# Attention stage: running sums regrouped from four quarters to two halves, the two exponentials merged, and semaphores thinned

A Trainium2 kernel in raw Bass, reviewed for correctness before it was run.

## The reference

~~~python
import numpy as np
import jax
import jax.numpy as jnp
def _softmax(x, axis=-1):
    return jax.nn.softmax(x, axis=axis)
def _gelu(x):
    return jax.nn.gelu(x, approximate=True)
def _silu(x):
    return jax.nn.silu(x)
def _sigmoid(x):
    return jax.nn.sigmoid(x)
def _layernorm(x, axis=-1, eps=1e-05):
    m = jnp.mean(x, axis=axis, keepdims=True)
    v = jnp.var(x, axis=axis, keepdims=True)
    return (x - m) / jnp.sqrt(v + eps)
def _scatter_add(tgt, idx, src, axis=0):
    return tgt.at[idx].add(src)
def _segment_sum(src, seg, n):
    return jax.ops.segment_sum(src, seg, n)
kernel_name = 'mk_gnn_preln_d2_gnn_r8_5284cc'
def setup_inputs(seed: int=0):
    np.random.seed(seed)
    _w = jnp.asarray
    def _rec_inputs():
        import jax
        import jax.numpy as jnp
        _gk = jax.random.key(seed)
        x = -0.0003713 + 1 * jax.random.normal(jax.random.fold_in(_gk, 1), (12500, 256), jnp.float32)
        src = jax.random.randint(jax.random.fold_in(_gk, 2), (200000,), 0, 12500, jnp.int32)
        dst = jnp.minimum((12500 * jax.random.uniform(jax.random.fold_in(_gk, 3), (200000,)) ** 2.0).astype(jnp.int32), 99999)
        _o = jnp.argsort(dst, stable=True)
        src = src[_o]
        dst = dst[_o]
        edge_attr_96 = -4.21973e-05 + 0.999841 * jax.random.normal(jax.random.fold_in(_gk, 12), (200000, 96), jnp.float32)
        return (x, src, dst, edge_attr_96)
    x, src, dst, edge_attr_96 = _rec_inputs()
    def _L0_gnn_setup():
        import jax, jax.numpy as jnp
        import numpy as np
        N_NODES = 6250
        N_EDGES = 100000
        EDGE_F = 96
        NODE_F = 256
        GLOB_F = 64
        HIDDEN = 1024
        N_GRAPHS = 8
        MLP_IN = NODE_F + 3 * EDGE_F + GLOB_F
        key = jax.random.key(seed)
        ks = jax.random.split(key, 9)
        x = jax.random.normal(ks[0], (N_NODES, NODE_F), dtype=jnp.float32)
        edge_attr = jax.random.normal(ks[1], (N_EDGES, EDGE_F), dtype=jnp.float32)
        u = jax.random.normal(ks[2], (N_GRAPHS, GLOB_F), dtype=jnp.float32)
        W1 = jax.random.normal(ks[3], (MLP_IN, HIDDEN), dtype=jnp.float32) * (1.0 / np.sqrt(MLP_IN))
        b1 = jax.random.normal(ks[4], (HIDDEN,), dtype=jnp.float32) * 0.01
        W2 = jax.random.normal(ks[5], (HIDDEN, NODE_F), dtype=jnp.float32) * (1.0 / np.sqrt(HIDDEN))
        b2 = jax.random.normal(ks[6], (NODE_F,), dtype=jnp.float32) * 0.01
        edge_index = jax.random.randint(ks[7], (2, N_EDGES), 0, N_NODES, dtype=jnp.int64 if jax.config.jax_enable_x64 else jnp.int32)
        batch = jnp.sort(jax.random.randint(ks[8], (N_NODES,), 0, N_GRAPHS, dtype=jnp.int32))
        return {'x': x, 'edge_attr': edge_attr, 'u': u, 'W1': W1, 'b1': b1, 'W2': W2, 'b2': b2, 'edge_index': edge_index, 'batch': batch}
    _L0_gnn_all = _L0_gnn_setup()
    _L0_gnn_in = {k: v for k, v in _L0_gnn_all.items() if k in ('u', 'W1', 'b1', 'W2', 'b2')}
    del _L0_gnn_all
    def _L1_gnn_setup():
        import jax, jax.numpy as jnp
        import numpy as np
        N = 6250
        E = 100000
        IN = 256
        HID = 64
        HEADS = 4
        OUT = 256
        NEG_SLOPE = 0.2
        def _gat_layer(x, src, dst, W, a_src, a_dst, b, heads, concat):
            n = x.shape[0]
            h = (x @ W).reshape(n, heads, -1)
            al_s = jnp.einsum('nhf,hf->nh', h, a_src)
            al_d = jnp.einsum('nhf,hf->nh', h, a_dst)
            e = jax.nn.leaky_relu(al_s[src] + al_d[dst], NEG_SLOPE)
            m = jax.lax.stop_gradient(jax.ops.segment_max(e, dst, num_segments=n))
            ex = jnp.exp(e - m[dst])
            denom = jax.ops.segment_sum(ex, dst, num_segments=n)
            alpha = ex / (denom[dst] + 1e-16)
            out = jax.ops.segment_sum(h[src] * alpha[:, :, None], dst, num_segments=n)
            out = out.reshape(n, -1) if concat else out.mean(axis=1)
            return out + b
        key = jax.random.key(seed)
        ks = jax.random.split(key, 12)
        s = 0.1
        return {'x': jax.random.normal(ks[0], (N, IN), jnp.float32), 'edge_index': jax.random.randint(ks[1], (2, E), 0, N, dtype=jnp.int32), 'W1': jax.random.normal(ks[2], (IN, HEADS * HID), jnp.float32) * s, 'att_src1': jax.random.normal(ks[3], (HEADS, HID), jnp.float32) * s, 'att_dst1': jax.random.normal(ks[4], (HEADS, HID), jnp.float32) * s, 'b1': jnp.zeros((HEADS * HID,), jnp.float32), 'W2': jax.random.normal(ks[5], (HEADS * HID, OUT), jnp.float32) * s, 'att_src2': jax.random.normal(ks[6], (1, OUT), jnp.float32) * s, 'att_dst2': jax.random.normal(ks[7], (1, OUT), jnp.float32) * s, 'b2': jnp.zeros((OUT,), jnp.float32)}
    _L1_gnn_all = _L1_gnn_setup()
    _L1_gnn_in = {k: v for k, v in _L1_gnn_all.items() if k in ('W1', 'att_src1', 'att_dst1', 'b1', 'W2', 'att_src2', 'att_dst2', 'b2')}
    del _L1_gnn_all
    return {'x': x, 'src': src, 'dst': dst, 'edge_attr_96': edge_attr_96, 'L0_gnn_u': _L0_gnn_in['u'], 'L0_gnn_W1': _L0_gnn_in['W1'], 'L0_gnn_b1': _L0_gnn_in['b1'], 'L0_gnn_W2': _L0_gnn_in['W2'], 'L0_gnn_b2': _L0_gnn_in['b2'], 'L1_gnn_W1': _L1_gnn_in['W1'], 'L1_gnn_att_src1': _L1_gnn_in['att_src1'], 'L1_gnn_att_dst1': _L1_gnn_in['att_dst1'], 'L1_gnn_b1': _L1_gnn_in['b1'], 'L1_gnn_W2': _L1_gnn_in['W2'], 'L1_gnn_att_src2': _L1_gnn_in['att_src2'], 'L1_gnn_att_dst2': _L1_gnn_in['att_dst2'], 'L1_gnn_b2': _L1_gnn_in['b2']}
def reference(x, src, dst, edge_attr_96, L0_gnn_u, L0_gnn_W1, L0_gnn_b1, L0_gnn_W2, L0_gnn_b2, L1_gnn_W1, L1_gnn_att_src1, L1_gnn_att_dst1, L1_gnn_b1, L1_gnn_W2, L1_gnn_att_src2, L1_gnn_att_dst2, L1_gnn_b2):
    import jax
    import jax.numpy as jnp
    def _L0_gnn_ref(x, edge_attr, u, W1, b1, W2, b2, edge_index, batch):
        import jax, jax.numpy as jnp
        import numpy as np
        N_NODES = 6250
        N_EDGES = 100000
        EDGE_F = 96
        NODE_F = 256
        GLOB_F = 64
        HIDDEN = 1024
        N_GRAPHS = 8
        MLP_IN = NODE_F + 3 * EDGE_F + GLOB_F
        col = edge_index[1]
        n = x.shape[0]
        out1 = jax.ops.segment_sum(edge_attr, col, num_segments=n)
        cnt = jax.ops.segment_sum(jnp.ones((edge_attr.shape[0], 1), edge_attr.dtype), col, num_segments=n)
        out2 = jax.ops.segment_max(edge_attr, col, num_segments=n)
        out2 = jnp.where(cnt > 0, out2, jnp.zeros_like(out2))
        out3 = out1 / jnp.maximum(cnt, 1.0)
        h = jnp.concatenate([x, out1, out2, out3, u[batch]], axis=1)
        h = jax.nn.relu(h @ W1 + b1) @ W2 + b2
        return h + x
    def _L1_gnn_ref(x, edge_index, W1, att_src1, att_dst1, b1, W2, att_src2, att_dst2, b2):
        import jax, jax.numpy as jnp
        import numpy as np
        N = 6250
        E = 100000
        IN = 256
        HID = 64
        HEADS = 4
        OUT = 256
        NEG_SLOPE = 0.2
        def _gat_layer(x, src, dst, W, a_src, a_dst, b, heads, concat):
            n = x.shape[0]
            h = (x @ W).reshape(n, heads, -1)
            al_s = jnp.einsum('nhf,hf->nh', h, a_src)
            al_d = jnp.einsum('nhf,hf->nh', h, a_dst)
            e = jax.nn.leaky_relu(al_s[src] + al_d[dst], NEG_SLOPE)
            m = jax.lax.stop_gradient(jax.ops.segment_max(e, dst, num_segments=n))
            ex = jnp.exp(e - m[dst])
            denom = jax.ops.segment_sum(ex, dst, num_segments=n)
            alpha = ex / (denom[dst] + 1e-16)
            out = jax.ops.segment_sum(h[src] * alpha[:, :, None], dst, num_segments=n)
            out = out.reshape(n, -1) if concat else out.mean(axis=1)
            return out + b
        n = x.shape[0]
        loop = jnp.arange(n, dtype=edge_index.dtype)
        ei = jnp.concatenate([edge_index, jnp.stack([loop, loop])], axis=1)
        src, dst = (ei[0], ei[1])
        h = _gat_layer(x, src, dst, W1, att_src1, att_dst1, b1, HEADS, True)
        h = jax.nn.elu(h)
        out = _gat_layer(h, src, dst, W2, att_src2, att_dst2, b2, 1, False)
        return out
    edge_index = jnp.stack([src, dst])
    batch0 = jnp.zeros((12500,), jnp.int32)
    h = jnp.maximum(_layernorm(x, axis=-1), 0.0)
    x = x + _L0_gnn_ref(h, edge_attr_96, L0_gnn_u, L0_gnn_W1, L0_gnn_b1, L0_gnn_W2, L0_gnn_b2, edge_index, batch0)
    h = jnp.maximum(_layernorm(x, axis=-1), 0.0)
    x = x + _L1_gnn_ref(h, edge_index, L1_gnn_W1, L1_gnn_att_src1, L1_gnn_att_dst1, L1_gnn_b1, L1_gnn_W2, L1_gnn_att_src2, L1_gnn_att_dst2, L1_gnn_b2)
    return x
_drawn_inputs = setup_inputs
def setup_inputs(seed=0):
    import zlib
    import numpy as np
    out = dict(_drawn_inputs(seed))
    spreads = {'L1_gnn_b1': (0.0, 0.1), 'L1_gnn_b2': (0.0, 0.1)}
    factors = {'L0_gnn_b1': 8.0, 'L0_gnn_b2': 8.0, 'L1_gnn_att_dst1': 3.874, 'L1_gnn_att_dst2': 5.247}
    for name, (base, spread) in spreads.items():
        noise = np.random.default_rng([zlib.crc32(name.encode()), seed]).standard_normal(out[name].shape)
        drawn = base * np.exp(spread * noise) if base else spread * noise
        out[name] = jnp.asarray(drawn.astype(out[name].dtype))
    for name, factor in factors.items():
        out[name] = (out[name] * factor).astype(out[name].dtype)
    return out
~~~

## The kernel before

This version passed the check below.

Parts that the change does not touch are left out, as marked.

~~~python
import numpy as np
from contextlib import ExitStack, contextmanager
import concourse.bass as bass
from concourse import mybir
F32 = mybir.dt.float32
BF16 = mybir.dt.bfloat16
I32 = mybir.dt.int32
ALU = mybir.AluOpType
ACT = mybir.ActivationFunctionType
AX = mybir.AxisListType
P = 128
XF = 256
EF = 96
BIG = 1e30
LN_EPS = 1e-5
PAD_NODE = 1 << 20
GROUP = 23
SLOTS = 3
PARTS = 4
PD = XF // PARTS
class Shapes:
    def __init__(self, nodes, edges):
        self.N, self.E = nodes, edges
        self.NT = -(-nodes // (14 * P)) * 14
        self.NP = self.NT * P
        self.ET = -(-edges // (32 * P)) * 32
        self.EP = self.ET * P
        self.EA = -(-edges // (GROUP * P)) * GROUP
        self.EAP = self.EA * P
# ... lines 30 to 36 left out
def stage(nc, tag):
    used = []
    def sem(name):
        used.append(nc.alloc_semaphore(f"{tag}_{name}"))
# ... lines 41 to 45 left out
class Chain:
    def __init__(self, eng, sem):
        self.eng, self.sem, self.n = eng, sem, 0
    def mark(self, ins):
        ins.then_inc(self.sem, 1)
        self.n += 1
        return self.n
    def wait(self):
        self.eng.wait_ge(self.sem, self.n)
    def __call__(self, ins):
        self.mark(ins)
        self.wait()
def attention(nc, s, layer, H, keep, dr, io):
    EA = s.EA
    W = XF + 2 * H
    V = XF + H
    D = XF // H
    HP = H * P
    groups = s.groups
    last = groups[-1]
    table, rows_out, first = dr[f"table{layer}"], dr[f"sums{layer}"], dr[f"first{layer}"]
    with stage(nc, f"attention{layer}") as (c, sem):
        sb = lambda n, sh, dt=F32: c.enter_context(nc.sbuf_tensor(f"{n}{layer}", sh, dt))
        pb = lambda n, size=512: c.enter_context(nc.psum_tensor(f"{n}{layer}", [P, size], F32))
        rows = sb("rows_", [P, SLOTS, GROUP, W])
        ad = sb("ad_", [P, EA, H])
        own = sb("own_", [P, W])
        z = sb("z_", [P, GROUP, H])
        zm = sb("zm_", [P, GROUP, H])
        fa = sb("fa_", [P, H])
        fade = sb("fade_", [P, H])
        carried_w = sb("carried_w_", [P, H])
        totals = sb("totals_", [P, PARTS, PD, 1 + GROUP])
        mask = sb("mask_", [P, 2, PD, 1 + GROUP])
        diag = sb("diag_", [P, H, P])
        flows = sb("flows_", [P, H, P])
        flowsT = sb("flowsT_", [P, H, P])
        top = sb("top_", [P, H])
        new = sb("new_", [P, H])
        old = sb("old_", [P, H])
        fix = sb("fix_", [P, W])
        turned = [pb(f"turned{i}_", 3 * 512) for i in range(2)]
        pB, pT = pb("pB_"), pb("pT_")
        pO = turned[0][:, 0:512]
        leaky = pB[:, 0:GROUP * H].rearrange("p (k h) -> p k h", h=H)
        fw = pB[:, P:P + H * GROUP].rearrange("p (h k) -> p h k", h=H)
        weights = pT[:, 0:GROUP * H].rearrange("p (k h) -> p k h", h=H)
        spare = rows[:, SLOTS - 1, :, :].rearrange("p k w -> p (k w)")
        nat, nat_prev = spare[:, 0:EA].bitcast(I32), spare[:, EA:2 * EA].bitcast(I32)
        lead, small = spare[:, 2 * EA:3 * EA], spare[:, 3 * EA:3 * EA + 4]
        lower = flows[:, 0, :]
        gath_in = [sem(f"gath_in{i}") for i in range(SLOTS)]
        stored = [sem(f"stored{i}") for i in range(SLOTS)]
        own_in, first_in, nat_in = sem("own_in"), sem("first_in"), sem("nat_in")
        ready, ends_ready, ends_spread, prepared = sem("ready"), sem("ends_ready"), sem("ends_spread"), sem("prepared")
        vec, zm_ready, fa_ready, w_ready, fade_ready = sem("vec_"), sem("zm_ready"), sem("fa_ready"), sem("w_ready"), sem("fade_ready")
        masked, moved, summed, rowed = sem("masked"), sem("moved"), sem("summed"), sem("rowed")
        tops_ready, tops_spread, fix_in, exponents, flows_ready = (sem(n) for n in ("tops_ready", "tops_spread", "fix_in", "exponents", "flows_ready"))
        flows_turned, flows_copied, carried, vec_t, fixed = (sem(n) for n in ("flows_turned", "flows_copied", "carried", "vec_t", "fixed"))
        block = c.enter_context(nc.Block())
        runs = lambda view: view.rearrange("(p e) -> p e", p=P)
        outv = rows_out.rearrange("(p e) f -> p (e f)", p=P)
        @block.sync
        def _(sp):
            if layer == 1:
                sp.dma_start(nat, runs(io["dst"][0:s.EAP])).then_inc(nat_in, 16)
                sp.dma_start(nat_prev, runs(io["dst_prev"][0:s.EAP])).then_inc(nat_in, 16)
            sp.wait_ge(keep["first_out"], 16 * s.NT * layer)
            sp.dma_start(ad[:, :, :].rearrange("p e h -> p (e h)"),
                         first[0:s.EAP, :].rearrange("(p e) h -> p (e h)", p=P)).then_inc(first_in, 16)
            for g in groups:
                sp.wait_ge(rowed, PARTS * (g.n + 1))
                sp.dma_start(outv[:, g.first * W:g.end * W],
                             rows[:, g.slot, :, :].rearrange("p k w -> p (k w)")).then_inc(stored[g.slot], 16)
        @block.gpsimd
        def _(p):
            p.indirect_dma_start(out=own[:, :], out_offset=None, in_=table,
                                 in_offset=bass.IndirectOffsetOnAxis(ap=keep["dst0"][:, 0:1], axis=0)).then_inc(own_in, 16)
            for g in groups:
                if layer == 1 and g.n == SLOTS - 1:
                    p.wait_ge(prepared, 1)
                if g.use:
                    p.wait_ge(stored[g.slot], 16 * g.use)
                    p.wait_ge(moved, g.n - SLOTS + 1)
                for k in range(GROUP):
                    e = g.first + k
                    p.indirect_dma_start(
                        out=rows[:, g.slot, k, :], out_offset=None, in_=table,
                        in_offset=bass.IndirectOffsetOnAxis(ap=keep["src"][:, e:e + 1], axis=0),
                    ).then_inc(gath_in[g.slot], 16)
            for i in range(SLOTS):
                p.wait_ge(stored[i], 16 * len(groups[i::SLOTS]))
            p.indirect_dma_start(out=fix[:, :], out_offset=None, in_=rows_out,
                                 in_offset=bass.IndirectOffsetOnAxis(ap=keep["head"][:, 0:1], axis=0)).then_inc(fix_in, 16)
# ... lines 140 to 143 left out
        def _(pe):
            if layer == 1:
                pe.wait_ge(ends_ready, 1)
                pe.matmul(pB[:, 0:P], keep["ones"][:, :], diag[:, 0, :], start=True, stop=True).then_inc(ends_spread, 1)
            pe.wait_ge(tops_ready, 1)
            pe.matmul(pB[:, 0:HP], keep["ones"][:, :], diag[:, :, :].rearrange("p h q -> p (h q)"),
                      start=True, stop=True).then_inc(tops_spread, 1)
            pe.wait_ge(flows_ready, 2)
            for h in range(H):
                mm = pe.transpose(pT[:, h * P:(h + 1) * P], flows[:, h, :], keep["ident"][:, :])
            mm.then_inc(flows_turned, 1)
            pe.wait_ge(flows_copied, 1)
            pe.wait_ge(rowed, PARTS * len(groups))
            ends = rows[:, last.slot, GROUP - 1, :]
            for h in range(H):
                pe.matmul(pO[:, h * D:(h + 1) * D], flowsT[:, h, :], ends[:, h * D:(h + 1) * D], start=True, stop=True,
                          skip_group_check=True)
                mm = pe.matmul(pO[:, XF + h:XF + h + 1], flowsT[:, h, :], ends[:, XF + h:XF + h + 1], start=True, stop=True,
                               skip_group_check=True)
            mm.then_inc(carried, 1)
        @block.scalar
        def _(a):
            def spread_mask(g):
                if g.n > 1:
                    a.wait_ge(summed, PARTS * (g.n - 1))
                held = keep["same"][:, g.first:g.end].unsqueeze(1).to_broadcast([P, PD, GROUP])
                a.activation(mask[:, g.n % 2, :, 1:], held, ACT.Copy).then_inc(masked, 1)
            if layer == 1:
                a.wait_ge(prepared, 1)
            spread_mask(groups[0])
            for g in groups:
                a.wait_ge(zm_ready, g.n + 1)
                a.activation(weights, zm[:, :, :], ACT.Exp).then_inc(w_ready, 1)
                if g.n:
                    a.wait_ge(fa_ready, g.n)
                    a.activation(fade[:, :], fa[:, :], ACT.Exp).then_inc(fade_ready, 1)
                if g is not last:
                    spread_mask(groups[g.n + 1])
                for q in range(PARTS):
                    a.wait_ge(summed, PARTS * g.n + q + 1)
                    a.activation(rows[:, g.slot, :, q * PD:(q + 1) * PD],
                                 totals[:, q, :, 1:].rearrange("p d k -> p k d"), ACT.Copy).then_inc(rowed, 1)
            a.wait_ge(exponents, 2)
            a.activation(flows[:, :, :], flows[:, :, :], ACT.Exp).then_inc(flows_ready, 1)
            a.activation(old[:, :], old[:, :], ACT.Exp).then_inc(flows_ready, 1)
            a.wait_ge(flows_turned, 1)
            a.activation(flowsT[:, :, :].rearrange("p h q -> p (h q)"), pT[:, 0:HP], ACT.Copy).then_inc(flows_copied, 1)
        @block.vector
        def _(v):
            link = Chain(v, vec)
            def prepare():
# ... lines 195 to 215 left out
            def destination_scores():
# ... lines 217 to 219 left out
                for h in range(H):
                    link(v.tensor_tensor_scan(ad[:, :, h], keep["same"][:, :], ad[:, :, h], 0.0, ALU.mult, ALU.add))
            def before(g):
                return rows[:, groups[g.n - 1].slot, GROUP - 1, :]
            def maxima(g):
                here, off = rows[:, g.slot, :, :], keep["off"]
                v.wait_ge(gath_in[g.slot], g.landed)
                link(v.tensor_tensor(z[:, :, :], here[:, :, XF:V], ad[:, g.first:g.end, :], ALU.add))
                link(v.scalar_tensor_tensor(out=leaky, in0=z[:, :, :], scalar=0.2, in1=z[:, :, :], op0=ALU.mult, op1=ALU.max))
                for h in range(H):
                    start = before(g)[:, V + h:V + h + 1] if g.n else -BIG
                    link.mark(v.tensor_tensor_scan(fw[:, h, :], off[:, g.first:g.end], leaky[:, :, h], start, ALU.add, ALU.max))
                link.wait()
                for h in range(H):
                    link.mark(v.tensor_tensor_scan(here[:, ::-1, V + h], off[:, g.first + 1:g.end + 1][:, ::-1],
                                                   fw[:, h, ::-1], -BIG, ALU.add, ALU.max))
                link.wait()
                v.tensor_tensor(zm[:, :, :], leaky, here[:, :, V:W], ALU.subtract).then_inc(zm_ready, 1)
                if g.n:
                    v.scalar_tensor_tensor(out=fa[:, :], in0=before(g)[:, V:W], scalar=off[:, g.first:g.first + 1],
                                           in1=here[:, 0, V:W], op0=ALU.add, op1=ALU.subtract).then_inc(fa_ready, 1)
            def sum_weights(g):
                here = rows[:, g.slot, :, :]
                v.wait_ge(w_ready, g.n + 1)
                if g.n:
                    v.wait_ge(fade_ready, g.n)
                    link(v.tensor_tensor(carried_w[:, :], before(g)[:, XF:V], fade[:, :], ALU.mult))
                    v.sem_inc(moved, 1)
                for h in range(H):
                    start = carried_w[:, h:h + 1] if g.n else 0.0
                    link.mark(v.tensor_tensor_scan(here[:, :, XF + h], keep["same"][:, g.first:g.end], weights[:, :, h],
                                                   start, ALU.mult, ALU.add))
            def turn(g, q):
                h = q * H // PARTS
                into = turned[q % 2][:, :].rearrange("p (d k) -> p d k", k=1 + GROUP)
                if g.n:
                    link.mark(v.tensor_scalar(into[:, :, 0], totals[:, q, :, GROUP], fade[:, h:h + 1], None, ALU.mult))
                else:
                    link.mark(v.memset(into[:, :, 0], 0.0))
                return link.mark(v.tensor_tensor(into[:, :, 1:].rearrange("p d k -> p k d"), rows[:, g.slot, :, q * PD:(q + 1) * PD],
                                                 weights[:, :, h:h + 1].to_broadcast([P, GROUP, PD]), ALU.mult))
            def add_up(g, q, at):
                v.wait_ge(vec, at)
                if not q:
                    v.wait_ge(masked, g.n + 1)
                if g.n:
                    v.wait_ge(rowed, PARTS * (g.n - 1) + q + 1)
                v.tensor_tensor_scan(totals[:, q, :, :].rearrange("p d k -> p (d k)"), mask[:, g.n % 2, :, :].rearrange("p d k -> p (d k)"),
                                     turned[q % 2][:, :], 0.0, ALU.mult, ALU.add).then_inc(summed, 1)
            def running_sums(g):
                ready_at = [turn(g, 0), turn(g, 1)]
                for q in range(PARTS):
                    add_up(g, q, ready_at[q])
                    if q + 2 < PARTS:
                        v.wait_ge(summed, PARTS * g.n + q + 1)
                        ready_at.append(turn(g, q + 2))
            if layer == 1:
                prepare()
            v.memset(mask[:, :, :, 0], 0.0)
            destination_scores()
            for g in groups:
                maxima(g)
                if g is last:
                    done = Chain(v, vec_t)
                    v.tensor_tensor(diag[:, :, :], keep["ident"][:, :].unsqueeze(1).to_broadcast([P, H, P]),
                                    rows[:, g.slot, GROUP - 1, V:W].unsqueeze(2).to_broadcast([P, H, P]), ALU.mult).then_inc(tops_ready, 1)
                sum_weights(g)
                running_sums(g)
            v.wait_ge(tops_spread, 1)
            done(v.tensor_tensor(flows[:, :, :], pB[:, 0:HP].rearrange("p (h q) -> p h q", h=H),
                                 keep["flow"][:, :].unsqueeze(1).to_broadcast([P, H, P]), ALU.add))
            done(v.tensor_reduce(top[:, :], flows[:, :, :], AX.X, ALU.max))
            v.wait_ge(fix_in, 16)
            done(v.tensor_tensor(new[:, :], fix[:, V:W], top[:, :], ALU.max))
            v.tensor_tensor(flows[:, :, :], flows[:, :, :], new[:, :].unsqueeze(2).to_broadcast([P, H, P]),
                            ALU.subtract).then_inc(exponents, 1)
            v.tensor_tensor(old[:, :], fix[:, V:W], new[:, :], ALU.subtract).then_inc(exponents, 1)
            v.wait_ge(exponents, 2)
            done(v.tensor_copy(fix[:, V:W], new[:, :]))
# ... lines 299 to 302 left out
            v.wait_ge(carried, 1)
            v.tensor_tensor(fix[:, 0:V], fix[:, 0:V], pO[:, 0:V], ALU.add).then_inc(fixed, 1)
            v.wait_ge(fixed, 1)
class At:
    def __init__(self, turn, k, per=2):
        self.turn, self.k, self.per = turn, k, per
        self.n = turn * per + k
# ... lines 310 to 312 left out
    def plus(self, d):
        return At(self.turn, self.k + d, self.per)
def steps(eng, first, loop_first, loop_end, end, step, per=2):
    for n in range(first, loop_first):
        step(At(0, n, per), n)
# ... lines 318 to 324 left out
def edge_chains(nc, s, io, dr, keep):
    NT, NP, ET = s.NT, s.NP, s.ET
    JB = 14
    NBL = NT // JB
    COUNTS = 3
    EW = s.EP // P
    G = next(g for g in range(16, 0, -1) if EW % g == 0)
    GB = G // 2
    BW = EW // 2
    BLOCKS = s.EP // 2
    NS = s.NT // 2
    HID = io["w1"].shape[1]
    HC = HID // P
    GF = io["u"].shape[1]
    N2 = 2 * P
    XB = 3
    NG = EW // G
    BUFS = 3
    with stage(nc, "edge_chains") as (c, sem):
        sb = lambda n, sh, dt=F32: c.enter_context(nc.sbuf_tensor(n, sh, dt))
# ... lines 345 to 375 left out
        pU = [c.enter_context(nc.psum_tensor(f"pU{i}", [P, 512], F32)) for i in range(3)]
# ... lines 377 to 416 left out
        pT = c.enter_context(nc.psum_tensor("pT_pre", [P, 2, N2], F32))
        pH = [c.enter_context(nc.psum_tensor(f"pH{i}", [P, 512], F32)) for i in range(4)]
# ... lines 419 to 439 left out
        LAST = (NG - 1) % BUFS
# ... lines 441 to 443 left out
        PAIR = max(1, NG // NS)
        SPREADS = [(c0, min(512, ET - c0)) for c0 in range(0, ET, 512)]
        def counted_by(b):
            return -(-JB * (b + 1) // COUNTS) - 1
        FULL_AT = {PAIR * counted_by(b) + 6: b for b in range(NBL)}
        EDGES_AT = {g + 7: b for g, b in FULL_AT.items()}
        END_AT = max(EDGES_AT)
        TURN_AT = -(-END_AT // PAIR)
        NODES_AT, COUNTS_AT, BACK_AT = END_AT + 4, END_AT + 7, END_AT + 10
        BLOCKS_AT = BACK_AT + 1
        HEADS_AT = BACK_AT + 6
        assert HEADS_AT < NG and PAIR == 2 and EW <= ET and G % 2 == 0
        @block.sync
        def _(sp):
# ... lines 458 to 469 left out
            for n in range(min(XB, NS)):
                load_x(n)
            sp.wait_ge(masked, 2)
            for q in range(2):
                sp.dma_start(dr["rows"][BLOCKS + q * P:BLOCKS + (q + 1) * P, :],
# ... lines 475 to 497 left out
            for i in range(BUFS):
                sp.wait_ge(stored[i], 16 * len(range(i, NG, BUFS)) + 16 * (i == LAST))
            sp.wait_ge(blank_out, 32)
        @block.scalar
        def _(a):
            def statistics(n):
# ... lines 504 to 507 left out
                for t in range(2):
                    a.activation(junk[:, t, :], x[:, q, t, :], ACT.Copy, accum_out=total[:, q, t:t + 1]).then_inc(totals, 1)
                a.wait_ge(totals, 4 * n + 2)
                a.activation(mean[:, q, :], total[:, q, :], ACT.Copy, scale=-1.0 / XF).then_inc(means, 1)
                a.wait_ge(means, n + 1)
                for t in range(2):
                    a.activation(junk[:, t, :], x[:, q, t, :], ACT.Square, bias=mean[:, q, t:t + 1],
                                 accum_out=square[:, q, t:t + 1]).then_inc(totals, 1)
                a.wait_ge(totals, 4 * n + 4)
                a.activation(root[:, q, :], square[:, q, :], ACT.Sqrt, bias=eps[:, :], scale=1.0 / XF).then_inc(roots, 1)
            def normal(n):
# ... lines 519 to 525 left out
            def turned_rows(n):
                a.wait_ge(t_ready, n + 1)
                if n >= 2:
                    a.wait_ge(product, HC * (n - 1))
                a.activation(hT[:, n % 2, :, :], pT[:, :, :], ACT.Copy).then_inc(t_copied, 1)
            def evict(n, ks):
                for k in ks:
# ... lines 533 to 542 left out
            a.dma_start(last_i[:, :], io["dst"].rearrange("(t e) -> t e", e=P)[:, P - 1:P]
                        .rearrange("t e -> e t"), allow_slow_non_contiguous=True).then_inc(last_in, 16)
            a.wait_ge(masked, 9)
            statistics(0)
            if NS > 1:
                statistics(1)
            for i, (c0, w) in enumerate(SPREADS):
                a.wait_ge(spread, i + 1)
                a.activation(last_all[:, c0:c0 + w], pU[i % 2][:, 0:w], ACT.Copy).then_inc(spread_copied, 1)
            normal(0)
            turned_rows(0)
            a.wait_ge(bias_added, 1)
            a.wait_ge(spread_copied, len(SPREADS))
            a.wait_ge(nodes_ready, 2)
            for n in range(NS):
# ... lines 558 to 570 left out
            for i in range(2):
                a.wait_ge(pre_out[i], 16 * len(range(i, NS, 2)))
        @block.gpsimd
        def _(g):
# ... lines 575 to 598 left out
            for i in range(BUFS):
                g.wait_ge(stored[i], 16 * len(range(i, NG, BUFS)) + 16 * (i == LAST))
            g.indirect_dma_start(out=fix[:, :, :].rearrange("p m f -> p (m f)"), out_offset=None, in_=dr["rows"],
                                 in_offset=bass.IndirectOffsetOnAxis(ap=head_i[:, 0:1], axis=0)).then_inc(fix_in, 16)
# ... lines 603 to 606 left out
        def _(pe):
# ... lines 608 to 618 left out
            def counts(n):
                if n == TURN_AT:
                    pe.wait_ge(end_ready, 1)
                    pe.transpose(pU[0][0:NT, 0:P], end[:, :], keep["ident"][:, :]).then_inc(end_turned, 1)
                if n == -(-NODES_AT // PAIR):
                    pe.wait_ge(nodes_turned, 1)
                    pe.matmul(pU[1][0:NT, 0:1], shift[0:NT, 0:NT], nodesT[:, P - 1:P], start=True, stop=True).then_inc(shifted, 1)
                if n == -(-COUNTS_AT // PAIR):
                    pe.wait_ge(counts_ready, 1)
                    pe.transpose(pU[0][:, 0:NT], cntT[:, :], keep["ident"][0:NT, 0:NT]).then_inc(counts_turned, 1)
            def turn(n):
                pe.wait_ge(h_ready, 2 * n + 2)
                if n >= 1:
# ... lines 632 to 657 left out
            for m in range(2):
                mm = pe.transpose(pE[:, 2 + m, :], last_run[:, m, :], keep["ident"][:, :])
            mm.then_inc(turned, 1)
            pe.wait_ge(carried, 3)
            for m in range(2):
# ... lines 663 to 665 left out
        def _(v):
            v.memset(begin[:, 0, :], 0.0).then_inc(masked, 1)
            v.memset(begin[:, 1, :], -BIG).then_inc(masked, 1)
            v.memset(eps[:, :], LN_EPS).then_inc(masked, 1)
            v.wait_ge(iotas_set, 1)
            v.tensor_copy(node[:, :], node_i[:, :]).then_inc(nodes_ready, 1)
# ... lines 672 to 674 left out
            v.wait_ge(nat_in, 32)
            v.tensor_tensor(same[:, :], nat[:, :], nat_prev[:, :], ALU.is_equal).then_inc(masked, 1)
            v.memset(joins[:, 0:1], 0.0).then_inc(masked, 1)
            v.wait_ge(masked, 5)
            v.tensor_tensor(joins[:, 1:BW], same[:, 1:EW - 1:2], same[:, 2:EW:2], ALU.mult).then_inc(masked, 1)
            v.tensor_scalar(cut[:, 0:1], same[:, 0:1], -1.0, BIG, ALU.add, ALU.mult).then_inc(masked, 1)
            v.tensor_scalar(cut[:, 1:2], same[:, EW - 1:EW], -1.0, BIG, ALU.add, ALU.mult).then_inc(masked, 1)
            v.wait_ge(masked, 8)
            v.tensor_scalar(parts_off[:, :], joins[:, :], -1.0, BIG, ALU.add, ALU.mult).then_inc(masked, 1)
            v.wait_ge(masked, 9)
            def scales(n):
                q = n % XB
# ... lines 687 to 817 left out
            for n in range(-(-NG // PAIR), NS):
                scales(n)
            v.memset(carryT[:, 0, 0:1], 0.0).then_inc(masked, 1)
            v.memset(carryT[:, 1, 0:1], -BIG).then_inc(masked, 1)
            v.wait_ge(chained, 2 * BW)
            v.tensor_scalar(last_run[:, 0, :], run[:, LAST, GB - 1, 0, :], same[:, EW - 1:EW], None,
                            ALU.mult).then_inc(last_masked, 1)
            v.tensor_scalar(last_run[:, 1, :], run[:, LAST, GB - 1, 1, :], cut[:, 1:2], None,
                            ALU.add).then_inc(last_masked, 1)
            v.wait_ge(turned, 1)
            v.tensor_copy(flagT[:, :, :], pE[:, 0:2, :]).then_inc(carried, 1)
            v.tensor_copy(endT[:, :, :], pE[:, 2:4, :]).then_inc(masked, 1)
            v.wait_ge(masked, 12)
            v.wait_ge(carried, 1)
            v.tensor_tensor_scan(carryT[:, 0, 1:P + 1], flagT[:, 0, :], endT[:, 0, :], carryT[:, 0, 0:1],
                                 ALU.mult, ALU.add).then_inc(carried, 1)
            v.tensor_tensor_scan(carryT[:, 1, 1:P + 1], flagT[:, 1, :], endT[:, 1, :], carryT[:, 1, 0:1],
                                 ALU.add, ALU.max).then_inc(carried, 1)
            v.wait_ge(back, 1)
            v.tensor_copy(carry[:, :, :], pC[:, :, :]).then_inc(masked, 1)
            v.wait_ge(masked, 13)
            v.wait_ge(fix_in, 16)
            v.scalar_tensor_tensor(out=fix[:, 0, :], in0=carry[:, 0, :], scalar=same[:, 0:1], in1=fix[:, 0, :],
                                   op0=ALU.mult, op1=ALU.add).then_inc(fixed, 1)
            v.scalar_tensor_tensor(out=fix[:, 1, :], in0=carry[:, 1, :], scalar=cut[:, 0:1], in1=fix[:, 1, :],
                                   op0=ALU.add, op1=ALU.max).then_inc(fixed, 1)
            v.wait_ge(fixed, 2)
def project_attention(v, chain, weights, att, tmp, H):
    for k in range(2):
        for m in range(2):
# ... lines 848 to 850 left out
def node_mlp(nc, s, io, dr, keep):
    NT, NS = s.NT, s.NT // 2
    HID = io["w1"].shape[1]
    HC = HID // P
    H = 4
    WG = XF + 2 * H
    N2 = 2 * P
    KK = HC // 2
    R = 3 * EF - 2 * P
    EA = s.EA
    BACK = 6
    with stage(nc, "node_mlp") as (c, sem):
        sb = lambda n, sh, dt=F32: c.enter_context(nc.sbuf_tensor(n, sh, dt))
        pb = lambda n: c.enter_context(nc.psum_tensor(n, [P, 512], F32))
# ... lines 865 to 927 left out
        LOOP = 19
        LOOP_END = LOOP + max(0, (NS - 2 - LOOP) // 2) * 2
# ... lines 930 to 932 left out
        tile2 = lambda view, n: view[bass.ds(n, 1), :, :, :].rearrange("o p t f -> (o p) t f")
        def all_steps(eng, step, first=-1):
            steps(eng, first, LOOP, LOOP_END, NS + 1, step)
        @block.sync
        def _(sp):
# ... lines 938 to 958 left out
            sp.dma_start(pre[:, 0, :, :], tile2(dr["pre"], 0)).then_inc(pre_in[0], 16)
            sp.dma_start(b2[:, :], io["b2"].unsqueeze(0).to_broadcast([P, XF])).then_inc(b2_in, 16)
            sp.dma_start(w2[:, :, :], io["w2"].rearrange("(k p) n -> p k n", p=P)).then_inc(w2_in, 16)
            sp.dma_start(dst0[:, :], io["dst"][0:s.EAP].rearrange("(p e) -> p e", p=P)[:, 0:1],
# ... lines 963 to 1081 left out
        def _(a):
# ... lines 1083 to 1113 left out
            for m, name in enumerate(("g1_src", "g1_dst")):
                a.dma_start(att[:, m, :], io[name].rearrange("h d -> (h d)").unsqueeze(0)
                            .to_broadcast([P, XF])).then_inc(wg_in, 16)
            a.dma_start(g2b[:, :], io["g2_b"].unsqueeze(0).to_broadcast([P, XF])).then_inc(g2b_in, 16)
            a.dma_start(g1b[:, 0:XF], io["g1_b"].unsqueeze(0).to_broadcast([P, XF])).then_inc(g1b_in, 16)
            a.dma_start(wg2[:, :, 0:XF], io["g2_w"].rearrange("(k p) n -> p k n", p=P)).then_inc(late_in, 16)
            for m, name in enumerate(("g2_src", "g2_dst")):
                a.dma_start(att2[:, m, :], io[name].rearrange("h d -> (h d)").unsqueeze(0)
                            .to_broadcast([P, XF])).then_inc(late_in, 16)
            all_steps(a, step)
        @block.vector
        def _(v):
# ... lines 1126 to 1131 left out
            def statistics(at, w, src):
# ... lines 1133 to 1139 left out
                v.wait_ge(stats[w], base + 4)
                v.tensor_scalar(var[:, w, :].unsqueeze(2), mv[:, w, :, 1:2], LN_EPS, None, ALU.add).then_inc(var_ready[w], 1)
            def inverse(at, w):
                v.wait_ge(root_ready[w], at.n + 1)
                v.reciprocal(rstd[:, w, :], root[:, w, :]).then_inc(stats[w], 1)
                v.wait_ge(stats[w], at.n * 5 + 5)
                v.scalar_tensor_tensor(out=nb[:, w, :].unsqueeze(2), in0=mv[:, w, :, 0:1], scalar=-1.0,
                                       in1=rstd[:, w, :].unsqueeze(2), op0=ALU.mult, op1=ALU.mult).then_inc(nb_ready[w], 1)
            def result(at, n):
                v.wait_ge(m2_ready, at.n + 1)
# ... lines 1150 to 1153 left out
            def biased(at, n):
                if n == 0:
                    v.wait_ge(g2b_in, 16)
                if n is None or n >= 2:
                    v.wait_ge(x1_out[at.par], at.half * 16)
                v.tensor_tensor(x1b[:, at.par, :, :], x1[:, at.par, :, :],
                                g2b[:, :].unsqueeze(1).to_broadcast([P, 2, XF]), ALU.add).then_inc(x1b_ready, 1)
            def joined_edges(at, n):
                v.wait_ge(agg_in[at.par], at.half * 96 + 96)
                if n is None or n >= 1:
                    v.wait_ge(feat_ready, at.n)
# ... lines 1165 to 1177 left out
            def features(at):
                v.wait_ge(mids, at.n * 8 + 8)
                for t in range(2):
# ... lines 1181 to 1186 left out
                    ins = v.tensor_scalar(feat[:, at.par, t, 2 * P:3 * P].rearrange("p (g r) -> p g r", g=4),
                                          whole[:, 0, EF - R:EF].unsqueeze(1).to_broadcast([P, 4, R]),
                                          inv[:, bass.ds(j, 1)], None, ALU.mult)
                ins.then_inc(feat_ready, 1)
            def add_first(at, kk):
                if kk == 0:
                    v.wait_ge(pre_in[at.par], at.half * 16 + 16)
                v.wait_ge(m1_ready, at.n * KK + (kk + 1))
                v.tensor_tensor(hid[:, at.par, 2 * kk:2 * kk + 2, :].rearrange("p k n -> p (k n)"), pM1[kk][:, :],
                                pre[:, at.par, 2 * kk:2 * kk + 2, :].rearrange("p k n -> p (k n)"), ALU.add).then_inc(m1_added, 1)
            def residual(at):
                v.wait_ge(h_ready, at.n * 2 + 2)
                v.tensor_tensor(res[:, at.par, :, :], x[:, at.par, :, :], hrow[:, at.par, :, :], ALU.add).then_inc(summed, 1)
                v.wait_ge(summed, at.n + 1)
                v.tensor_tensor(res[:, at.par, :, :], res[:, at.par, :, :],
                                b2[:, :].unsqueeze(1).to_broadcast([P, 2, XF]), ALU.add).then_inc(res_ready, 1)
            def step(at, n):
                nxt, prev = at.plus(1), at.plus(-1)
# ... lines 1205 to 1211 left out
                if front:
                    v.wait_ge(x_in[nxt.par], nxt.half * 16 + 16)
                    statistics(nxt, 0, x[:, nxt.par, :, :])
                if back:
# ... lines 1216 to 1235 left out
                if back:
                    for t in range(2):
                        v.wait_ge(go_ready, prev.n * 2 + (t + 1))
                        if t == 0 and (n is None or n >= 3):
                            v.wait_ge(g_out[prev.par], prev.half * 16)
                        v.tensor_copy(keep["ald"][:, bass.ds(prev.n * 2 + t, 1), :].rearrange("p o h -> p (o h)"),
                                      pGo[:, XF + H:WG]).then_inc(ald_ready, 1)
# ... lines 1243 to 1273 left out
PER = 7
class Shares:
    def __init__(self, nc, c, sem, s, layer, H, keep, dr):
# ... lines 1277 to 1280 left out
        sb = lambda n, sh: c.enter_context(nc.sbuf_tensor(f"{n}_c{layer}", sh, F32))
# ... lines 1282 to 1300 left out
    def maxima(self, v, chain, ch):
# ... lines 1302 to 1307 left out
        chain(v.tensor_tensor(ga, ga, self.top[:, :, :], ALU.subtract))
        v.tensor_tensor(gb, self.es[:, js, :], self.top[:, :, :], ALU.subtract).then_inc(self.exponents, 1)
    def exp(self, a, ch):
        part = self.shares[:, :, ch * self.CH:(ch + 1) * self.CH, :].rearrange("p m j h -> p m (j h)")
        a.wait_ge(self.exponents, ch + 1)
        a.activation(part, part, ACT.Exp).then_inc(self.exps, 1)
    def divide(self, v, chain, ch):
        H, js = self.H, slice(ch * self.CH, (ch + 1) * self.CH)
# ... lines 1316 to 1322 left out
def close_first(nc, s, H, io, dr, keep):
    NT, NS = s.NT, s.NT // 2
    D = XF // H
    WG = XF + 2
    N2 = 2 * P
    BUFS = 4
    with stage(nc, "close_first") as (c, sem):
        sb = lambda n, sh, dt=F32: c.enter_context(nc.sbuf_tensor(f"{n}_c1", sh, dt))
        pb = lambda n: c.enter_context(nc.psum_tensor(f"{n}_c1", [P, 512], F32))
# ... lines 1332 to 1342 left out
        pO = [c.enter_context(nc.psum_tensor(f"pO{i}_c1", [P, 2, 512], F32)) for i in range(2)]
# ... lines 1344 to 1354 left out
        def _(sp):
# ... lines 1356 to 1365 left out
            for i in range(BUFS):
                sp.wait_ge(out_done[i], 16 * len(range(i, NS, BUFS)))
        @block.gpsimd
        def _(g):
# ... lines 1370 to 1372 left out
            for n in range(NS):
                if n + 2 * PER < NS:
                    g.wait_ge(summed, n + 1)
                    sh.gather(g, n + 2 * PER)
                g.wait_ge(ald_ready, n + 1)
# ... lines 1378 to 1406 left out
        def _(a):
            sh.exp(a, 0)
            for n in range(1, NS + 2):
                m = n - 1
                if m < NS:
# ... lines 1412 to 1418 left out
                    a.wait_ge(below_ready, m + 1)
                    a.activation(ex[:, m % 2, :, :], below[:, m % 2, :, :], ACT.Exp, scale=-1.0).then_inc(ex_ready, 1)
                m = n - 2
                if m >= 0:
# ... lines 1423 to 1460 left out
def close_last(nc, s, H, io, dr, keep):
    NT, NS = s.NT, s.NT // 2
    BUFS = 6
    with stage(nc, "close_last") as (c, sem):
        sb = lambda n, sh, dt=F32: c.enter_context(nc.sbuf_tensor(f"{n}_c2", sh, dt))
# ... lines 1466 to 1523 left out
def setup(nc, s, keep):
    with stage(nc, "setup") as (c, sem):
        diag = c.enter_context(nc.sbuf_tensor("diag", [P, P], I32))
        cols = c.enter_context(nc.sbuf_tensor("cols", [P, P], I32))
# ... lines 1528 to 1541 left out
def gnn_layer_then_gat(nc, s, io):
    H1, H2 = io["g1_src"].shape[0], io["g2_src"].shape[0]
    dram = lambda n, sh, dt=F32: nc.dram_tensor(n, sh, dt).ap()
# ... lines 1545 to 1550 left out
    with ExitStack() as c:
        sb = lambda n, sh, dt=F32: c.enter_context(nc.sbuf_tensor(n, sh, dt))
# ... lines 1553 to 1558 left out
        for name in ("fix_out", "first_out", "sums_out"):
            keep[name] = c.enter_context(nc.semaphore(name))
        setup(nc, s, keep)
        with ExitStack() as c2:
            keep["lone"] = c2.enter_context(nc.sbuf_tensor("k_lone", [P, 4, s.NT], F32))
# ... lines 1564 to 1569 left out
_NAMES = dict(L0_gnn_u="u", L0_gnn_W1="w1", L0_gnn_b1="b1", L0_gnn_W2="w2", L0_gnn_b2="b2",
              L1_gnn_W1="g1_w", L1_gnn_att_src1="g1_src", L1_gnn_att_dst1="g1_dst", L1_gnn_b1="g1_b",
              L1_gnn_W2="g2_w", L1_gnn_att_src2="g2_src", L1_gnn_att_dst2="g2_dst", L1_gnn_b2="g2_b")
def kernel(**inputs):
# ... lines 1574 to 1589 left out
    io = {n: nc.dram_tensor(f"in_{n}", a.shape, mybir.dt.from_np(a.dtype), kind="ExternalInput").ap()
          for n, a in arrays.items()}
    io["out"] = nc.dram_tensor("out_x", (s.NP, XF), F32, kind="ExternalOutput").ap()
# ... lines 1593 to 1596 left out
~~~

## The change

The change reduces instruction and semaphore count in the per-group loop of `attention`. The weight exponents `zm` and the carry exponents `fa` now share one SBUF tile, so a single `Exp` writes both `weights` and `fade` into one PSUM bank. Feature sums are built in two halves of 128 columns through one six-bank PSUM buffer instead of four quarters through two three-bank buffers. Only the last of a run of vector instructions is now marked, and gathers are released by `summed` rather than by a separate `moved` semaphore.

~~~diff
--- before.py
+++ after.py
@@ -15,10 +15,10 @@
 LN_EPS = 1e-5
 PAD_NODE = 1 << 20
 GROUP = 23
 SLOTS = 3
-PARTS = 4
-PD = XF // PARTS
+HALF = XF // 2
+PD = XF // 4
 class Shapes:
     def __init__(self, nodes, edges):
         self.N, self.E = nodes, edges
         self.NT = -(-nodes // (14 * P)) * 14
@@ -70,37 +70,37 @@
         rows = sb("rows_", [P, SLOTS, GROUP, W])
         ad = sb("ad_", [P, EA, H])
         own = sb("own_", [P, W])
         z = sb("z_", [P, GROUP, H])
-        zm = sb("zm_", [P, GROUP, H])
-        fa = sb("fa_", [P, H])
-        fade = sb("fade_", [P, H])
+        GH = GROUP * H
+        zf = sb("zf_", [P, GH + H])
         carried_w = sb("carried_w_", [P, H])
-        totals = sb("totals_", [P, PARTS, PD, 1 + GROUP])
+        totals = sb("totals_", [P, 2, HALF, 1 + GROUP])
         mask = sb("mask_", [P, 2, PD, 1 + GROUP])
         diag = sb("diag_", [P, H, P])
         flows = sb("flows_", [P, H, P])
         flowsT = sb("flowsT_", [P, H, P])
         top = sb("top_", [P, H])
         new = sb("new_", [P, H])
         old = sb("old_", [P, H])
         fix = sb("fix_", [P, W])
-        turned = [pb(f"turned{i}_", 3 * 512) for i in range(2)]
+        turned = pb("turned_", 6 * 512)
         pB, pT = pb("pB_"), pb("pT_")
-        pO = turned[0][:, 0:512]
+        pO = turned[:, 0:512]
         leaky = pB[:, 0:GROUP * H].rearrange("p (k h) -> p k h", h=H)
         fw = pB[:, P:P + H * GROUP].rearrange("p (h k) -> p h k", h=H)
-        weights = pT[:, 0:GROUP * H].rearrange("p (k h) -> p k h", h=H)
+        zm, fa = zf[:, 0:GH].rearrange("p (k h) -> p k h", h=H), zf[:, GH:GH + H]
+        weights, fade = pT[:, 0:GH].rearrange("p (k h) -> p k h", h=H), pT[:, GH:GH + H]
         spare = rows[:, SLOTS - 1, :, :].rearrange("p k w -> p (k w)")
         nat, nat_prev = spare[:, 0:EA].bitcast(I32), spare[:, EA:2 * EA].bitcast(I32)
         lead, small = spare[:, 2 * EA:3 * EA], spare[:, 3 * EA:3 * EA + 4]
         lower = flows[:, 0, :]
         gath_in = [sem(f"gath_in{i}") for i in range(SLOTS)]
         stored = [sem(f"stored{i}") for i in range(SLOTS)]
         own_in, first_in, nat_in = sem("own_in"), sem("first_in"), sem("nat_in")
         ready, ends_ready, ends_spread, prepared = sem("ready"), sem("ends_ready"), sem("ends_spread"), sem("prepared")
-        vec, zm_ready, fa_ready, w_ready, fade_ready = sem("vec_"), sem("zm_ready"), sem("fa_ready"), sem("w_ready"), sem("fade_ready")
-        masked, moved, summed, rowed = sem("masked"), sem("moved"), sem("summed"), sem("rowed")
+        vec, zf_ready, w_ready = sem("vec_"), sem("zf_ready"), sem("w_ready")
+        masked, summed, rowed = sem("masked"), sem("summed"), sem("rowed")
         tops_ready, tops_spread, fix_in, exponents, flows_ready = (sem(n) for n in ("tops_ready", "tops_spread", "fix_in", "exponents", "flows_ready"))
         flows_turned, flows_copied, carried, vec_t, fixed = (sem(n) for n in ("flows_turned", "flows_copied", "carried", "vec_t", "fixed"))
         block = c.enter_context(nc.Block())
         runs = lambda view: view.rearrange("(p e) -> p e", p=P)
@@ -113,9 +113,9 @@
             sp.wait_ge(keep["first_out"], 16 * s.NT * layer)
             sp.dma_start(ad[:, :, :].rearrange("p e h -> p (e h)"),
                          first[0:s.EAP, :].rearrange("(p e) h -> p (e h)", p=P)).then_inc(first_in, 16)
             for g in groups:
-                sp.wait_ge(rowed, PARTS * (g.n + 1))
+                sp.wait_ge(rowed, 2 * g.n + 2)
                 sp.dma_start(outv[:, g.first * W:g.end * W],
                              rows[:, g.slot, :, :].rearrange("p k w -> p (k w)")).then_inc(stored[g.slot], 16)
         @block.gpsimd
         def _(p):
@@ -125,9 +125,9 @@
                 if layer == 1 and g.n == SLOTS - 1:
                     p.wait_ge(prepared, 1)
                 if g.use:
                     p.wait_ge(stored[g.slot], 16 * g.use)
-                    p.wait_ge(moved, g.n - SLOTS + 1)
+                    p.wait_ge(summed, 2 * (g.n - SLOTS + 1) + 1)
                 for k in range(GROUP):
                     e = g.first + k
                     p.indirect_dma_start(
                         out=rows[:, g.slot, k, :], out_offset=None, in_=table,
@@ -152,9 +152,9 @@
             for h in range(H):
                 mm = pe.transpose(pT[:, h * P:(h + 1) * P], flows[:, h, :], keep["ident"][:, :])
             mm.then_inc(flows_turned, 1)
             pe.wait_ge(flows_copied, 1)
-            pe.wait_ge(rowed, PARTS * len(groups))
+            pe.wait_ge(rowed, 2 * len(groups))
             ends = rows[:, last.slot, GROUP - 1, :]
             for h in range(H):
                 pe.matmul(pO[:, h * D:(h + 1) * D], flowsT[:, h, :], ends[:, h * D:(h + 1) * D], start=True, stop=True,
                           skip_group_check=True)
@@ -164,26 +164,24 @@
         @block.scalar
         def _(a):
             def spread_mask(g):
                 if g.n > 1:
-                    a.wait_ge(summed, PARTS * (g.n - 1))
+                    a.wait_ge(summed, 2 * (g.n - 1))
                 held = keep["same"][:, g.first:g.end].unsqueeze(1).to_broadcast([P, PD, GROUP])
                 a.activation(mask[:, g.n % 2, :, 1:], held, ACT.Copy).then_inc(masked, 1)
             if layer == 1:
                 a.wait_ge(prepared, 1)
             spread_mask(groups[0])
             for g in groups:
-                a.wait_ge(zm_ready, g.n + 1)
-                a.activation(weights, zm[:, :, :], ACT.Exp).then_inc(w_ready, 1)
-                if g.n:
-                    a.wait_ge(fa_ready, g.n)
-                    a.activation(fade[:, :], fa[:, :], ACT.Exp).then_inc(fade_ready, 1)
+                a.wait_ge(zf_ready, g.n + 1)
+                both = GH + H if g.n else GH
+                a.activation(pT[:, 0:both], zf[:, 0:both], ACT.Exp).then_inc(w_ready, 1)
                 if g is not last:
                     spread_mask(groups[g.n + 1])
-                for q in range(PARTS):
-                    a.wait_ge(summed, PARTS * g.n + q + 1)
-                    a.activation(rows[:, g.slot, :, q * PD:(q + 1) * PD],
-                                 totals[:, q, :, 1:].rearrange("p d k -> p k d"), ACT.Copy).then_inc(rowed, 1)
+                for half in range(2):
+                    a.wait_ge(summed, 2 * g.n + half + 1)
+                    a.activation(rows[:, g.slot, :, half * HALF:(half + 1) * HALF],
+                                 totals[:, half, :, 1:].rearrange("p d k -> p k d"), ACT.Copy).then_inc(rowed, 1)
             a.wait_ge(exponents, 2)
             a.activation(flows[:, :, :], flows[:, :, :], ACT.Exp).then_inc(flows_ready, 1)
             a.activation(old[:, :], old[:, :], ACT.Exp).then_inc(flows_ready, 1)
             a.wait_ge(flows_turned, 1)
@@ -227,53 +225,68 @@
                 link(v.tensor_tensor(z[:, :, :], here[:, :, XF:V], ad[:, g.first:g.end, :], ALU.add))
                 link(v.scalar_tensor_tensor(out=leaky, in0=z[:, :, :], scalar=0.2, in1=z[:, :, :], op0=ALU.mult, op1=ALU.max))
                 for h in range(H):
                     start = before(g)[:, V + h:V + h + 1] if g.n else -BIG
-                    link.mark(v.tensor_tensor_scan(fw[:, h, :], off[:, g.first:g.end], leaky[:, :, h], start, ALU.add, ALU.max))
-                link.wait()
+                    ins = v.tensor_tensor_scan(fw[:, h, :], off[:, g.first:g.end], leaky[:, :, h], start, ALU.add, ALU.max)
+                link(ins)
                 for h in range(H):
-                    link.mark(v.tensor_tensor_scan(here[:, ::-1, V + h], off[:, g.first + 1:g.end + 1][:, ::-1],
-                                                   fw[:, h, ::-1], -BIG, ALU.add, ALU.max))
-                link.wait()
-                v.tensor_tensor(zm[:, :, :], leaky, here[:, :, V:W], ALU.subtract).then_inc(zm_ready, 1)
+                    ins = v.tensor_tensor_scan(here[:, ::-1, V + h], off[:, g.first + 1:g.end + 1][:, ::-1],
+                                               fw[:, h, ::-1], -BIG, ALU.add, ALU.max)
+                link(ins)
+                ins = v.tensor_tensor(zm, leaky, here[:, :, V:W], ALU.subtract)
                 if g.n:
-                    v.scalar_tensor_tensor(out=fa[:, :], in0=before(g)[:, V:W], scalar=off[:, g.first:g.first + 1],
-                                           in1=here[:, 0, V:W], op0=ALU.add, op1=ALU.subtract).then_inc(fa_ready, 1)
-            def sum_weights(g):
-                here = rows[:, g.slot, :, :]
+                    ins = v.scalar_tensor_tensor(out=fa, in0=before(g)[:, V:W], scalar=off[:, g.first:g.first + 1],
+                                                 in1=here[:, 0, V:W], op0=ALU.add, op1=ALU.subtract)
+                ins.then_inc(zf_ready, 1)
+            def carry_weights(g):
                 v.wait_ge(w_ready, g.n + 1)
                 if g.n:
-                    v.wait_ge(fade_ready, g.n)
-                    link(v.tensor_tensor(carried_w[:, :], before(g)[:, XF:V], fade[:, :], ALU.mult))
-                    v.sem_inc(moved, 1)
+                    return link.mark(v.tensor_tensor(carried_w[:, :], before(g)[:, XF:V], fade, ALU.mult))
+            def sum_weights(g, at):
+                here = rows[:, g.slot, :, :]
+                if g.n:
+                    v.wait_ge(vec, at)
                 for h in range(H):
                     start = carried_w[:, h:h + 1] if g.n else 0.0
-                    link.mark(v.tensor_tensor_scan(here[:, :, XF + h], keep["same"][:, g.first:g.end], weights[:, :, h],
-                                                   start, ALU.mult, ALU.add))
-            def turn(g, q):
-                h = q * H // PARTS
-                into = turned[q % 2][:, :].rearrange("p (d k) -> p d k", k=1 + GROUP)
+                    v.tensor_tensor_scan(here[:, :, XF + h], keep["same"][:, g.first:g.end], weights[:, :, h],
+                                         start, ALU.mult, ALU.add)
+            def turn(g, half):
+                into = turned[:, :].rearrange("p (d k) -> p d k", k=1 + GROUP)
+                here = rows[:, g.slot, :, half * HALF:(half + 1) * HALF]
+                if not g.n:
+                    v.memset(into[:, :, 0], 0.0)
+                elif H == 1:
+                    v.tensor_scalar(into[:, :, 0], totals[:, half, :, GROUP], fade[:, 0:1], None, ALU.mult)
+                else:
+                    v.tensor_tensor(into[:, :, 0].rearrange("p (h d) -> p h d", d=D),
+                                    totals[:, half, :, GROUP].rearrange("p (h d) -> p h d", d=D),
+                                    fade[:, 2 * half:2 * half + 2].unsqueeze(2).to_broadcast([P, 2, D]), ALU.mult)
+                if H == 1:
+                    return link.mark(v.tensor_tensor(into[:, :, 1:].rearrange("p d k -> p k d"), here,
+                                                     weights[:, :, 0:1].to_broadcast([P, GROUP, HALF]), ALU.mult))
+                return link.mark(v.tensor_tensor(into[:, :, 1:].rearrange("p (h d) k -> p k h d", d=D),
+                                                 here.rearrange("p k (h d) -> p k h d", d=D),
+                                                 weights[:, :, 2 * half:2 * half + 2].unsqueeze(3).to_broadcast([P, GROUP, 2, D]),
+                                                 ALU.mult))
+            def add_up(g, half):
                 if g.n:
-                    link.mark(v.tensor_scalar(into[:, :, 0], totals[:, q, :, GROUP], fade[:, h:h + 1], None, ALU.mult))
-                else:
-                    link.mark(v.memset(into[:, :, 0], 0.0))
-                return link.mark(v.tensor_tensor(into[:, :, 1:].rearrange("p d k -> p k d"), rows[:, g.slot, :, q * PD:(q + 1) * PD],
-                                                 weights[:, :, h:h + 1].to_broadcast([P, GROUP, PD]), ALU.mult))
-            def add_up(g, q, at):
-                v.wait_ge(vec, at)
-                if not q:
-                    v.wait_ge(masked, g.n + 1)
-                if g.n:
-                    v.wait_ge(rowed, PARTS * (g.n - 1) + q + 1)
-                v.tensor_tensor_scan(totals[:, q, :, :].rearrange("p d k -> p (d k)"), mask[:, g.n % 2, :, :].rearrange("p d k -> p (d k)"),
-                                     turned[q % 2][:, :], 0.0, ALU.mult, ALU.add).then_inc(summed, 1)
+                    v.wait_ge(rowed, 2 * (g.n - 1) + half + 1)
+                held = mask[:, g.n % 2, :, :].rearrange("p d k -> p (d k)")
+                sums = totals[:, half, :, :].rearrange("p d k -> p (d k)")
+                n = PD * (1 + GROUP)
+                v.tensor_tensor_scan(sums[:, 0:n], held, turned[:, 0:n], 0.0, ALU.mult, ALU.add)
+                v.tensor_tensor_scan(sums[:, n:2 * n], held, turned[:, n:2 * n], 0.0, ALU.mult, ALU.add).then_inc(summed, 1)
             def running_sums(g):
-                ready_at = [turn(g, 0), turn(g, 1)]
-                for q in range(PARTS):
-                    add_up(g, q, ready_at[q])
-                    if q + 2 < PARTS:
-                        v.wait_ge(summed, PARTS * g.n + q + 1)
-                        ready_at.append(turn(g, q + 2))
+                carried_at = carry_weights(g)
+                first = turn(g, 0)
+                sum_weights(g, carried_at)
+                v.wait_ge(masked, g.n + 1)
+                v.wait_ge(vec, first)
+                add_up(g, 0)
+                v.wait_ge(summed, 2 * g.n + 1)
+                second = turn(g, 1)
+                v.wait_ge(vec, second)
+                add_up(g, 1)
             if layer == 1:
                 prepare()
             v.memset(mask[:, :, :, 0], 0.0)
             destination_scores()
@@ -282,9 +295,8 @@
                 if g is last:
                     done = Chain(v, vec_t)
                     v.tensor_tensor(diag[:, :, :], keep["ident"][:, :].unsqueeze(1).to_broadcast([P, H, P]),
                                     rows[:, g.slot, GROUP - 1, V:W].unsqueeze(2).to_broadcast([P, H, P]), ALU.mult).then_inc(tops_ready, 1)
-                sum_weights(g)
                 running_sums(g)
             v.wait_ge(tops_spread, 1)
             done(v.tensor_tensor(flows[:, :, :], pB[:, 0:HP].rearrange("p (h q) -> p h q", h=H),
                                  keep["flow"][:, :].unsqueeze(1).to_broadcast([P, H, P]), ALU.add))
~~~

## The check

The check is the build for the chip, then a run in the instruction-level simulator with its race detector on. The run must end, and the outputs must be finite and agree with the reference within bounds. The ways it can end:

A. it passes
B. a data race: two accesses to the same memory (SBUF, PSUM or DRAM) that nothing orders, a PSUM bank conflict among them
C. a semaphore race: a wait that different increments can meet, or an increment or clear that is not ordered with a wait and can change what the wait sees
D. deadlock or hang: instructions wait on each other for ever, whether the build finds the cycle, the simulator stops, or the run times out
E. NaN or inf turns up in an output or on the way
F. wrong values: finite, but they differ from the reference by more than the check allows
G. a read of memory that was never written or still holds another tile's data, or an access out of bounds
H. the build refuses the kernel: no space, an operand or instruction that the hardware rules do not allow, or a check of the builder such as low-precision accumulation
I. the chip stops the program with an error

## The review, before the run

Sizes: layer 1 has H=4, W=264, V=260, D=64; layer 2 has H=1, W=258, V=257, D=256. EA is 1564, so there are 68 groups of 23.

**PSUM space.** `turned` is 6*512 = 3072 fp32, exactly 128*(1+23). With `pB` and `pT` this makes eight banks, as before. `pT` holds at most 92+4 columns of weights and fade.

**`turned`, now a single buffer.** `turn(g,0)` writes it, and `v.wait_ge(vec, first)` precedes the scans. `v.wait_ge(summed, 2 * g.n + 1)` precedes `turn(g,1)`, and `vec >= second` precedes the last scans. Before `turn(g+1,0)`, the `link` waits of `maxima(g+1)` on later vector instructions cover those reads. Column 0 and columns 1..23 are both rewritten each time, so nothing unwritten is read. PE writes `pO` only after `rowed >= 2 * len(groups)`, which follows every scan.

**`pT`.** ACT writes it after `zf_ready >= g.n + 1`. That increment sits on a vector instruction issued after every read of the previous weights and fade, including the unmarked scans of `sum_weights`. Vector waits on `w_ready >= g.n + 1` before reading. Group 0 writes only `GH` columns, and nothing reads `fade` when `g.n` is 0.

**Unmarked instructions.** Only the last scan of each head loop is linked, and the `sum_weights` scans carry no increment. They rely on in-order completion within VectorE. The passing code relies on the same thing: `features` increments `feat_ready` only after its loop over `t`, for a reader on another engine. Real vector read-after-write pairs still have a wait: `z`, `leaky`, `fw`, `carried_w` (`v.wait_ge(vec, at)`) and `turned`.

**`zf`.** Both parts are written before the single `zf_ready` increment. The next group rewrites it only after `w_ready` has shown that the Exp finished.

**`totals`.** The scan for half h waits for `rowed >= 2*(g.n-1)+half+1`, the exact count when ACT has copied that half of the previous group. The carry column is read before the scan overwrites it, with a `vec` wait between them.

**`mask`.** `spread_mask(g)` waits for `summed >= 2*(g.n-1)`, so groups 0..g-2 are finished and the parity slot is free. Vector waits for `masked >= g.n+1`. Both scans use the same 1536-element mask, and its zero column restarts every feature row.

**`rows` reuse.** The gather for group G waits for its store and for `summed >= 2*(G-2)+1`. For G=3 that is 3, the first half of group 1. The last reads of group G-3 through `before(G-2)` are in `maxima` and `carry_weights`, both before that increment. The store waits for `rowed >= 2*g.n+2`, which follows `sum_weights` through `summed`.

**Progress.** ACT's mask for g+1 needs only groups up to g-1. Vector's `rowed` waits need only ACT's previous group. Gathers need group G-2, whose rows are already loaded. No cycle appears.

**Shapes and operands.** For H=4 the output is `p k h d` with steps 1, 1536 and 24. The row view matches it, and weights broadcast as [P,23,2,64], so there are three free dimensions. That suits the tensor-tensor layout of three 3-D patterns which the Trainium skill's page on DVE scalar operands and state mentions. Half 0 takes heads 0 and 1, half 1 takes heads 2 and 3, matching columns at D=64. For H=1 one weight serves 128 columns.

Every vector operation has at most one PSUM tensor input: `fade` pairs with `totals` or `before(g)`, and `weights` with `rows` or `same`. The skill's PSUM page sets that limit and says pointer scalars do not count, which covers `fade[:, 0:1]` in layer 2.

**Numerics.** The products and per-feature scans are the same arithmetic in the same order along edges.

**Least trusted place.** `turn` deserves the least trust: the new three-dimensional product operands, and the pointer scalar that moved from SBUF to PSUM. After it come the unmarked scans, should the race detector be stricter than the existing code suggests. Unshown lines could also mention a removed name, but the visible uses are all replaced.

Chances: A 86%, B 5%, C 1%, D 1%, E 1%, F 2%, G 1%, H 3%, I 0%.

Forecast: A

## The result

The version passed the check. It also gave the right result on a Trainium2 chip.

## Why

The result shows that the version builds, runs race-free in the simulator and gives right values, on the chip too. No run with a part left out is shown. The reasons below come from the code, and each slip named is not run.

**Thinned marks.** Only the last scan of each head loop passes through `link(ins)`, and the scans in `sum_weights` have no increment. They are covered because a later vector instruction on the same queue carries the increment. The `XF + h` columns are written before `add_up(g, 0)` raises `summed`. ACT waits on `summed`, raises `rowed`, and the store waits on `sp.wait_ge(rowed, 2 * g.n + 2)`. Putting the mark on an instruction ahead of the last scan would have left that scan's write unordered with its reader.

**Merged exponent.** `zf_ready` rises once per group, on `zm` in group 0 and on `fa` afterwards, so `a.wait_ge(zf_ready, g.n + 1)` counts exactly. Keeping an increment on both instructions would have let ACT run ahead from the second group on. `both = GH + H if g.n else GH` matters as well: `fa` is unwritten in group 0, and a full-width `Exp` there would read memory never written.

**One product buffer.** `turned` has 3072 columns, which is 128 rows of 24. The second half may overwrite it only after `v.wait_ge(summed, 2 * g.n + 1)`, whose increment sits on the second of the two scans that read it. Moving that increment to the first scan would have left no wait between the second scan's reads and the writes of `turn(g, 1)`, and ACT could have copied the half's sums before the second scan wrote them.

**Split scans.** `n = PD * (1 + GROUP)` is 64 * 24 = 1536, a whole number of feature rows. Each row begins at a zero mask column, so starting the second scan from 0.0 loses nothing, and one 64-row mask serves both. A split that is not a multiple of 24 would cut a feature in two and give wrong sums.

**Gather release.** The gather for group G waits for `summed >= 2 * (G - 2) + 1`; for the fourth group (G = 3) that is 3, the first half of group 1. By then `maxima` and `carry_weights` of group 1 have read group 0's last row. A threshold one lower is already met when group 0 ends, and the gather could then overwrite that row before it is read. The store wait does not close this gap, since it shows only that group 0 was written out.

**Totals.** Vector waits for `rowed >= 2 * (g.n - 1) + half + 1`, so ACT has copied that half of the previous group. The carry column is read in `turn`, and the wait on `vec` precedes the scan that overwrites it.

**Heads.** With H = 4, D is 64, so a 128-column half holds exactly two heads. `fade[:, 2 * half:2 * half + 2]` and the matching slice of `weights` pick those two. Using the H = 1 branch for layer 1 would scale three of the four heads by the first head's factor.

**Operands.** The product has three free dimensions, [P, 23, 2, 64], and each printed vector operation of `attention` takes at most one tensor input from PSUM. The build accepted the layouts, and the chip's right result supports them.

The evidence does not settle whether every wait is needed, how much margin each has, or whether the kernel became faster.

## On a chip

A simulator pass leaves open whether an unmarked vector instruction's result has landed by the time something that waits on a later marked one reads it. The Trainium skill's page "VectorE: DVE Perf Modes" reports stale same-engine reads on trn2 when writer and reader are consecutive operations and no semaphore separates them, so the waits kept on `vec` matter there. The right chip result supports this version, but it is not stated how often it was run.

## The review in hindsight

The forecast was right. The deciding step was the count for the gather: "For G=3 that is 3, the first half of group 1", followed by placing both reads through `before` ahead of that increment. The accounts of `turned`, `mask` and `totals` likewise tie each reuse to a named wait.

The chosen weakest place, the three-dimensional product and the scalar moved to PSUM, turned out sound.

One support was thinner than stated. The review leaned on `features` as a precedent "for a reader on another engine", but the reader of `feat` is not in the printed lines, nor is all of that loop. The printed code shows that `feat_ready` is raised after the loop over `t`, and the one printed wait on it, in `joined_edges`, is on the vector engine itself. The stronger argument was already in the review: a later increment on the same vector queue stands between each unmarked scan and its cross-engine reader.

## What to carry to other kernels

When semaphores are merged or thinned, recount every remaining wait per trip and check that the surviving increment sits on the last instruction of the run it stands for. When a release moves to another semaphore, find the last reader of the old data and check that the new threshold cannot be met before it. Keep a wait between a vector write and a vector read of the same bytes, since the skill's measurements show stale reads between consecutive operations without one. When a scan is split and the second scan starts from 0.0, check that the cut falls where the mask restarts it.
